# Two graph-attention layers with typed edges, layer norms and residual additions

A Trainium2 kernel in raw Bass, and a series of changes to it. Each change is traced through the code, then its result is given.

`constants` loads the weights, folds the attention vectors into `wa`, and builds the identity, the selector `sel` and the broadcast rows. For each of 16 batches, `general_path` normalises `xs` into `hs`, transposes it into `hT`, and runs eight 128-row tiles of a four-type attention layer, then eight tiles of a four-head, five-type layer. The tensor engine fills `ps_e`, `ps_t` and `ps_o`, the scalar engine copies and exponentiates, the vector engine masks, reduces and normalises, and the sync engine moves `adj_t`, `xs` and `ot`. Order between engines comes from semaphores, most of whose wait values in `general_path` are computed from the loop counters, and `Steps` counts the vector engine's own completed instructions so that it can wait on itself.

## The inputs

The reference program's inputs, by name, type and shape:

~~~text
x: float32 [16, 1024, 256]
adj: int32 [16, 1024, 1024]
L0_gnn_a_0: float32 [256, 1]
L0_gnn_a_1: float32 [256, 1]
L0_gnn_a_2: float32 [256, 1]
L0_gnn_a_3: float32 [256, 1]
L1_gnn_W: float32 [4, 256, 64]
L1_gnn_a_src: float32 [4, 5, 64]
L1_gnn_a_dst: float32 [4, 5, 64]
L1_gnn_bias: float32 [4, 64]
L1_gnn_ln_gamma: float32 [4, 64]
L1_gnn_ln_beta: float32 [4, 64]
~~~

## The kernel

This version passes the check below.

~~~python
from contextlib import ExitStack
import concourse.bass as bass
from concourse import mybir
ALU = mybir.AluOpType
ACT = mybir.ActivationFunctionType
F32 = mybir.dt.float32
BF16 = mybir.dt.bfloat16
I32 = mybir.dt.int32
U8 = mybir.dt.uint8
AX_X = mybir.AxisListType.X
P = 128
B, N, D = 16, 1024, 256
R = N // P
C = D // P
K0 = 4
H, E, T1 = 4, 64, 5
HT = H * T1
WN = D + 2 * HT
LN_EPS = 1e-5
HEAD_EPS = 1e-6
SLOPE0, SLOPE1 = 0.2, 0.01
NEG0, NEG1 = -9000000000000000.0, -1000000000.0
class Steps:
    def __init__(self, eng, sem, start=0):
        self.eng, self.sem, self.start, self.n = eng, sem, start, 0
    def did(self, ins):
        ins.then_inc(self.sem, 1)
        self.n += 1
    def settle(self):
        self.eng.wait_ge(self.sem, self.start + self.n)
def constants(nc, ctx, ins):
    sb = lambda name, shape, dt: ctx.enter_context(nc.sbuf_tensor(name, shape, dt))
    sem = lambda name: ctx.enter_context(nc.semaphore(name))
    k = {
        "ident": sb("ident", [P, P], F32),
        "aT": sb("aT", [P, C, K0], F32),
        "wa": sb("wa", [P, C, WN], F32),
        "sel": sb("sel", [2 * HT, HT, P], F32),
        "bgb": sb("bgb", [P, 3, D], F32),
        "eps": sb("eps", [P, 2], F32),
    }
    ident, aT, wa, sel, bgb, eps = (k[n] for n in ("ident", "aT", "wa", "sel", "bgb", "eps"))
    with ExitStack() as own:
        tb = lambda name, shape, dt: own.enter_context(nc.sbuf_tensor(name, shape, dt))
        pb = lambda name, shape: own.enter_context(nc.psum_tensor(name, shape, F32))
        sm = lambda name: own.enter_context(nc.semaphore(name))
        attn_rows = tb("attn_rows", [2 * HT, E], F32)
        attn_cols = tb("attn_cols", [E, 2 * HT], F32)
        wT = tb("wT", [E, H, D], F32)
        rows = tb("rows", [1, 3, D], F32)
        ones = tb("ones", [1, P], F32)
        ps_wT = pb("ps_wT", [P, 2, 512])
        ps_wa = pb("ps_wa", [P, C, 2 * HT])
        ps_rows = pb("ps_rows", [P, 2, 512])
        ps_at = pb("ps_at", [P, 512])
        w_in, rows_in, attn_in = sm("w_in"), sm("rows_in"), sm("attn_in")
        filled, ident_ready, turned, turned_out, folded, spread = (
            sm(n) for n in ("filled", "ident_ready", "turned", "turned_out", "folded", "spread"))
        block = own.enter_context(nc.Block())
        @block.sync
        def _(sp):
            for h in range(H):
                sp.dma_start(wa[:, :, h * E:(h + 1) * E],
                             ins["L1_gnn_W"][h].rearrange("(c p) e -> p c e", p=P)).then_inc(w_in, 16)
            for k_, name in enumerate(["L0_gnn_a_0", "L0_gnn_a_1", "L0_gnn_a_2", "L0_gnn_a_3"]):
                sp.dma_start(aT[:, :, k_:k_ + 1],
                             ins[name].rearrange("(c p) o -> p c o", p=P),
                             allow_slow_non_contiguous=True).then_inc(w_in, 16)
            sp.wait_ge(w_in, 16 * (H + K0))
        @block.scalar
        def _(act):
            for i, name in enumerate(["L1_gnn_a_src", "L1_gnn_a_dst"]):
                act.dma_start(attn_rows[i * HT:(i + 1) * HT, :],
                              ins[name].rearrange("h t e -> (h t) e")).then_inc(attn_in, 16)
            for i, name in enumerate(["L1_gnn_bias", "L1_gnn_ln_gamma", "L1_gnn_ln_beta"]):
                act.dma_start(rows[:, i, :], ins[name].rearrange("(o h) e -> o (h e)", o=1)).then_inc(rows_in, 16)
            act.wait_ge(rows_in, 48)
        @block.gpsimd
        def _(pool):
            pool.memset(ident[:], 0.0).then_inc(filled, 1)
            pool.memset(sel[:], 0.0).then_inc(filled, 1)
            pool.memset(ones[:], 1.0).then_inc(filled, 1)
            pool.memset(eps[:, 0:1], LN_EPS).then_inc(filled, 1)
            pool.memset(eps[:, 1:2], HEAD_EPS).then_inc(filled, 1)
            pool.wait_ge(filled, 5)
            pool.affine_select(out=ident[:], in_=ident[:], compare_op=ALU.not_equal, fill=1.0, base=0,
                               pattern=[[-1, P]], channel_multiplier=1).then_inc(ident_ready, 1)
            pool.affine_select(out=sel[:], in_=sel[:], compare_op=ALU.not_equal, fill=1.0, base=-HT,
                               pattern=[[-1, HT], [0, P]], channel_multiplier=1).then_inc(ident_ready, 1)
            pool.wait_ge(ident_ready, 2)
        @block.tensor
        def _(pe):
            pe.wait_ge(ident_ready, 2)
            pe.wait_ge(w_in, 16 * (H + K0))
            pe.wait_ge(attn_in, 32)
            for h in range(H):
                for c in range(C):
                    last = pe.transpose(ps_wT[0:E, h // 2, (h % 2) * D + c * P:(h % 2) * D + (c + 1) * P],
                                        wa[:, c, h * E:(h + 1) * E], ident[:])
            last = pe.transpose(ps_at[0:E, 0:2 * HT], attn_rows[:], ident[0:2 * HT, 0:2 * HT])
            last.then_inc(turned, 1)
            pe.wait_ge(rows_in, 48)
            pe.wait_ge(filled, 5)
            flat = rows[:, :, :].rearrange("p a d -> p (a d)")
            pe.matmul(ps_rows[:, 0, :], ones[:], flat[:, 0:512], start=True, stop=True)
            pe.matmul(ps_rows[:, 1, 0:D], ones[:], flat[:, 512:768], start=True, stop=True).then_inc(spread, 1)
            pe.wait_ge(turned_out, 2)
            for c in range(C):
                for h in range(H):
                    for s in range(2):
                        col = s * HT + h * T1
                        last = pe.matmul(ps_wa[:, c, col:col + T1], wT[:, h, c * P:(c + 1) * P],
                                         attn_cols[:, col:col + T1], start=True, stop=True)
            last.then_inc(folded, 1)
        @block.vector
        def _(dve):
            dve.wait_ge(turned, 1)
            dve.tensor_copy(wT[:].rearrange("p (a b) d -> p a (b d)", a=2), ps_wT[0:E, :, :]).then_inc(turned_out, 1)
            dve.tensor_copy(attn_cols[:], ps_at[0:E, 0:2 * HT]).then_inc(turned_out, 1)
            dve.wait_ge(spread, 1)
            flat = bgb[:].rearrange("p a d -> p (a d)")
            dve.tensor_copy(flat[:, 0:512], ps_rows[:, 0, :])
            dve.tensor_copy(flat[:, 512:768], ps_rows[:, 1, 0:D])
            dve.wait_ge(folded, 1)
            dve.tensor_copy(wa[:, :, D:WN], ps_wa[:])
    return k
def general_path(nc, k, ins, out, flag):
    x, adj = ins["x"], ins["adj"]
    ident, aT, wa, sel, bgb, eps = (k[n] for n in ("ident", "aT", "wa", "sel", "bgb", "eps"))
    with ExitStack() as ctx:
        sb = lambda name, shape, dt: ctx.enter_context(nc.sbuf_tensor("g_" + name, shape, dt))
        pb = lambda name, shape: ctx.enter_context(nc.psum_tensor("g_" + name, shape, F32))
        sem = lambda name: ctx.enter_context(nc.semaphore("g_" + name))
        xs = sb("xs", [P, R, D], F32)
        hs = sb("hs", [P, R, D], F32)
        hT = sb("hT", [P, C, N], F32)
        stats = sb("stats", [P, R, 6], F32)
        mv = sb("mv", [P, R, 2], F32)
        sd = sb("sd", [P, R], F32)
        rstd = sb("rstd", [P, R], F32)
        shift = sb("shift", [P, R], F32)
        adj_t = sb("adj_t", [P, N], I32)
        masks = sb("masks", [P, T1 + 1, N], U8)
        lhs = sb("lhs", [P, K0, C, P], F32)
        S = sb("S", [P, N], F32)
        tmp = sb("tmp", [P, N], F32)
        probs = sb("probs", [P, N], F32)
        pT = sb("pT", [P, R, P], F32)
        neg = sb("neg", [P, N], F32)
        nm = sb("nm", [P, 1], F32)
        rs = sb("rs", [P, 1], F32)
        rinv = sb("rinv", [P, 1], F32)
        hw = sb("hw", [P, R, WN], F32)
        hwt = sb("hwt", [P, WN], F32)
        eT = sb("eT", [2 * HT, N], F32)
        dst = sb("dst", [P, HT, N], F32)
        ot = sb("ot", [P, D], F32)
        hst = sb("hst", [P, H, 6], F32)
        hmv = sb("hmv", [P, H, 2], F32)
        hsd = sb("hsd", [P, H], F32)
        hrs = sb("hrs", [P, H], F32)
        ps_e = pb("ps_e", [P, 4, 512])
        ps_t = pb("ps_t", [P, 2, 512])
        ps_o = pb("ps_o", [P, 512])
        x_in, adj_in, masked = sem("x_in"), sem("adj_in"), sem("masked")
        stats_ready, sd_ready, norm_ready, h_ready = sem("stats_ready"), sem("sd_ready"), sem("norm_ready"), sem("h_ready")
        hT_psum, hT_ready = sem("hT_psum"), sem("hT_ready")
        ln_step, t0_step, t1_step = sem("ln_step"), sem("t0_step"), sem("t1_step")
        lhs_ready, e_ready, e_copied, e_used = sem("lhs_ready"), sem("e_ready"), sem("e_copied"), sem("e_used")
        m_ready, p_ready, pt_psum, pt_ready = sem("m_ready"), sem("p_ready"), sem("pt_psum"), sem("pt_ready")
        o_ready, o_used = sem("o_ready"), sem("o_used")
        proj_ready, proj_used, row_ready, row_used = sem("proj_ready"), sem("proj_used"), sem("row_ready"), sem("row_used")
        src_ready, z_ready, z_used = sem("src_ready"), sem("z_ready"), sem("z_used")
        m1_ready, p1_ready, pt1_psum, pt1_ready, o1_ready, o1_used = (
            sem(n) for n in ("m1_ready", "p1_ready", "pt1_psum", "pt1_ready", "o1_ready", "o1_used"))
        hst_ready, hsd_ready, out_ready, out_stored = sem("hst_ready"), sem("hsd_ready"), sem("out_ready"), sem("out_stored")
        idle = sb("idle", [P, 1], F32)
        neg_ready = sem("neg_ready")
        block = ctx.enter_context(nc.Block())
        def stand(signal, value):
            nc.vector.wait_ge(signal, value)
            nc.vector.memset(idle[:], 0.0)
        def guarded(eng, body):
            if flag is None:
                body()
            else:
                need = eng.value_load(flag, min_val=0, max_val=1)
                with eng.If(need > 0):
                    body()
        @block.sync
        def _(sp):
            def body():
                with sp.Fori(0, B) as b:
                    sp.wait_ge(out_stored, b * (16 * R))
                    sp.dma_start(xs[:], x[b, :, :].rearrange("(r p) d -> p r d", p=P)).then_inc(x_in, 16)
                    for layer in range(2):
                        with sp.Fori(0, R) as t:
                            sp.wait_ge(masked, b * (2 * R) + layer * R + t)
                            sp.dma_start(adj_t[:], adj[b, bass.ts(t, P), :]).then_inc(adj_in, 16)
                            if layer:
                                sp.wait_ge(out_ready, b * R + t + 1)
                                sp.dma_start(out[b, bass.ts(t, P), :], ot[:]).then_inc(out_stored, 16)
                sp.wait_ge(out_stored, 16 * R * B)
            guarded(sp, body)
        @block.tensor
        def _(pe):
            def transpose_h(n):
                pe.wait_ge(h_ready, n)
                for r in range(R):
                    for c in range(C):
                        last = pe.transpose(ps_e[:, 2 * c + r // 4, (r % 4) * P:(r % 4 + 1) * P],
                                            hs[:, r, c * P:(c + 1) * P], ident[:])
                last.then_inc(hT_psum, 1)
            def transpose_p():
                for j in range(R):
                    last = pe.transpose(ps_t[:, j // 4, (j % 4) * P:(j % 4 + 1) * P],
                                        probs[:, j * P:(j + 1) * P], ident[:])
                return last
            def body():
                with pe.Fori(0, B) as b:
                    transpose_h(b * 2 + 1)
                    with pe.Fori(0, R) as t:
                        n = b * R + t
                        pe.wait_ge(hT_ready, b * 2 + 1)
                        pe.wait_ge(lhs_ready, n + 1)
                        for q in range(K0):
                            pe.wait_ge(e_used, n * K0 + max(q - 1, 0))
                            for half in range(2):
                                for c in range(C):
                                    last = pe.matmul(ps_e[:, 2 * (q % 2) + half, :], lhs[:, q, c, :],
                                                     hT[:, c, half * 512:(half + 1) * 512],
                                                     start=(c == 0), stop=(c == C - 1))
                            last.then_inc(e_ready, 1)
                        pe.wait_ge(p_ready, n + 1)
                        transpose_p().then_inc(pt_psum, 1)
                        pe.wait_ge(pt_ready, n + 1)
                        for j in range(R):
                            last = pe.matmul(ps_o[:, 0:D], pT[:, j, :], hs[:, j, :],
                                             start=(j == 0), stop=(j == R - 1))
                        last.then_inc(o_ready, 1)
                    transpose_h(b * 2 + 2)
                    pe.wait_ge(hT_ready, b * 2 + 2)
                    for r in range(R):
                        if r >= 4:
                            pe.wait_ge(proj_used, b * R + r - 3)
                        for c in range(C):
                            last = pe.matmul(ps_e[:, r % 4, 0:WN], hT[:, c, r * P:(r + 1) * P], wa[:, c, :],
                                             start=(c == 0), stop=(c == C - 1))
                        last.then_inc(proj_ready, 1)
                    for half in range(2):
                        for c in range(C):
                            last = pe.matmul(ps_t[0:2 * HT, half, :], wa[:, c, D:WN],
                                             hT[:, c, half * 512:(half + 1) * 512],
                                             start=(c == 0), stop=(c == C - 1))
                    last.then_inc(row_ready, 1)
                    pe.wait_ge(row_used, b * (HT + 1) + 1)
                    pe.wait_ge(proj_used, b * R + R)
                    for r in range(HT):
                        if r >= 2:
                            pe.wait_ge(row_used, b * (HT + 1) + r)
                        for half in range(2):
                            last = pe.matmul(ps_e[:, 2 * (r % 2) + half, :], sel[:, r, :],
                                             eT[:, half * 512:(half + 1) * 512], start=True, stop=True)
                        last.then_inc(row_ready, 1)
                    with pe.Fori(0, R) as t:
                        for h in range(H):
                            n = b * (R * H) + t * H + h
                            pe.wait_ge(p1_ready, n + 1)
                            transpose_p().then_inc(pt1_psum, 1)
                            pe.wait_ge(pt1_ready, n + 1)
                            pe.wait_ge(o1_used, b * (R * H) + t * H)
                            for j in range(R):
                                last = pe.matmul(ps_o[:, h * E:(h + 1) * E], pT[:, j, :],
                                                 hw[:, j, h * E:(h + 1) * E], start=(j == 0), stop=(j == R - 1))
                            last.then_inc(o1_ready, 1)
            guarded(pe, body)
        @block.scalar
        def _(act):
            def norm(n):
                act.wait_ge(stats_ready, n)
                act.activation(sd[:], mv[:, :, 1], ACT.Sqrt, bias=eps[:, 0:1]).then_inc(sd_ready, 1)
                act.wait_ge(norm_ready, n)
                for r in range(R):
                    last = act.activation(hs[:, r, :], xs[:, r, :], ACT.Relu,
                                          bias=shift[:, r:r + 1], scale=rstd[:, r:r + 1])
                last.then_inc(h_ready, 1)
            def body():
                with act.Fori(0, B) as b:
                    norm(b * 2 + 1)
                    with act.Fori(0, R) as t:
                        n = b * R + t
                        for q in range(K0):
                            act.wait_ge(e_ready, n * K0 + q + 1)
                            act.wait_ge(e_used, n * K0 + q)
                            act.activation(tmp[:], ps_e[:, 2 * (q % 2):2 * (q % 2) + 2, :].rearrange("p a n -> p (a n)"),
                                           ACT.Copy).then_inc(e_copied, 1)
                        act.wait_ge(m_ready, n + 1)
                        act.activation(probs[:], S[:], ACT.Exp, bias=nm[:], accum_out=rs[:]).then_inc(p_ready, 1)
                        act.wait_ge(pt_psum, n + 1)
                        act.activation(pT[:].rearrange("p j i -> p (j i)"), ps_t[:].rearrange("p a n -> p (a n)"),
                                       ACT.Copy).then_inc(pt_ready, 1)
                    norm(b * 2 + 2)
                    act.wait_ge(row_ready, b * (HT + 1) + 1)
                    act.activation(eT[:], ps_t[0:2 * HT].rearrange("p a n -> p (a n)"), ACT.Copy).then_inc(row_used, 1)
                    for r in range(HT):
                        act.wait_ge(row_ready, b * (HT + 1) + r + 2)
                        act.activation(dst[:, r, :], ps_e[:, 2 * (r % 2):2 * (r % 2) + 2, :].rearrange("p a n -> p (a n)"),
                                       ACT.Copy).then_inc(row_used, 1)
                    act.wait_ge(row_used, b * (HT + 1) + HT + 1)
                    with act.Fori(0, R) as t:
                        act.wait_ge(src_ready, b * R + t + 1)
                        for h in range(H):
                            n = b * (R * H) + t * H + h
                            for q in range(T1):
                                act.wait_ge(z_used, n * T1 + q)
                                col = D + h * T1 + q
                                act.activation(tmp[:], dst[:, h * T1 + q, :], ACT.Identity,
                                               bias=hwt[:, col:col + 1]).then_inc(z_ready, 1)
                            act.wait_ge(m1_ready, n + 1)
                            act.activation(probs[:], S[:], ACT.Exp, bias=nm[:], accum_out=rs[:]).then_inc(p1_ready, 1)
                            act.wait_ge(pt1_psum, n + 1)
                            act.activation(pT[:].rearrange("p j i -> p (j i)"), ps_t[:].rearrange("p a n -> p (a n)"),
                                           ACT.Copy).then_inc(pt1_ready, 1)
                        act.wait_ge(hst_ready, b * R + t + 1)
                        act.activation(hsd[:], hmv[:, :, 1], ACT.Sqrt, bias=eps[:, 1:2]).then_inc(hsd_ready, 1)
            guarded(act, body)
        LN_STEPS, T0_STEPS, T1_STEPS = 2, 3 + K0, 7 + 4 * H
        @block.vector
        def _(dve):
            def norm(n, first):
                s = Steps(dve, ln_step, first)
                for r in range(R):
                    last = dve.bn_stats(stats[:, r, :], xs[:, r, :])
                s.did(last)
                stand(s.sem, s.start + s.n)
                for r in range(R):
                    last = dve.bn_aggr(mv[:, r, :], stats[:, r, :])
                last.then_inc(stats_ready, 1)
                dve.wait_ge(sd_ready, n)
                s.did(dve.reciprocal(rstd[:], sd[:]))
                s.settle()
                dve.scalar_tensor_tensor(shift[:], mv[:, :, 0], -1.0, rstd[:], ALU.mult, ALU.mult).then_inc(norm_ready, 1)
                dve.wait_ge(hT_psum, n)
                for c in range(C):
                    last = dve.tensor_copy(hT[:, c, :], ps_e[:, 2 * c:2 * c + 2, :].rearrange("p a n -> p (a n)"))
                last.then_inc(hT_ready, 1)
                stand(hT_ready, n)
                assert s.n == LN_STEPS
            def body():
                dve.memset(neg[:], NEG1).then_inc(neg_ready, 1)
                dve.wait_ge(neg_ready, 1)
                with dve.Fori(0, B) as b:
                    dve.wait_ge(x_in, b * 16 + 16)
                    norm(b * 2 + 1, b * (2 * LN_STEPS))
                    with dve.Fori(0, R) as t:
                        n = b * R + t
                        s = Steps(dve, t0_step, n * T0_STEPS)
                        for q in range(K0):
                            for c in range(C):
                                last = dve.tensor_scalar(lhs[:, q, c, :], hT[:, c, bass.ts(t, P)],
                                                         aT[:, c, q:q + 1], None, ALU.mult)
                        last.then_inc(lhs_ready, 1)
                        dve.wait_ge(adj_in, b * (32 * R) + t * 16 + 16)
                        for q in range(K0):
                            last = dve.tensor_scalar(masks[:, q, :], adj_t[:], float(q + 1), None, ALU.is_equal)
                        last.then_inc(masked, 1)
                        s.did(dve.memset(S[:], NEG0))
                        s.settle()
                        dve.wait_ge(masked, b * (2 * R) + t + 1)
                        for q in range(K0):
                            dve.wait_ge(e_copied, n * K0 + q + 1)
                            s.did(dve.scalar_tensor_tensor(
                                tmp[:], ps_e[:, 2 * (q % 2):2 * (q % 2) + 2, :].rearrange("p a n -> p (a n)"),
                                SLOPE0, tmp[:], ALU.mult, ALU.max))
                            stand(s.sem, s.start + s.n)
                            dve.copy_predicated(S[:], masks[:, q, :], tmp[:]).then_inc(e_used, 1)
                        dve.wait_ge(e_used, n * K0 + K0)
                        dve.tensor_reduce(nm[:], S[:], AX_X, ALU.max, negate=True).then_inc(m_ready, 1)
                        dve.wait_ge(o_ready, n + 1)
                        s.did(dve.reciprocal(rinv[:], rs[:]))
                        s.settle()
                        s.did(dve.scalar_tensor_tensor(xs[:, bass.ts(t, 1), :].rearrange("p a d -> p (a d)"), ps_o[:, 0:D], rinv[:],
                                                       xs[:, bass.ts(t, 1), :].rearrange("p a d -> p (a d)"), ALU.mult, ALU.add))
                        s.settle()
                        assert s.n == T0_STEPS
                    norm(b * 2 + 2, b * (2 * LN_STEPS) + LN_STEPS)
                    for r in range(R):
                        dve.wait_ge(proj_ready, b * R + r + 1)
                        dve.tensor_copy(hw[:, r, :], ps_e[:, r % 4, 0:WN]).then_inc(proj_used, 1)
                    stand(proj_used, b * R + R)
                    with dve.Fori(0, R) as t:
                        n = b * R + t
                        s = Steps(dve, t1_step, n * T1_STEPS)
                        dve.tensor_copy(hwt[:], hw[:, bass.ts(t, 1), :].rearrange("p a d -> p (a d)")).then_inc(src_ready, 1)
                        dve.wait_ge(src_ready, n + 1)
                        dve.wait_ge(adj_in, b * (32 * R) + t * 16 + (16 * R + 16))
                        for q in range(T1 + 1):
                            last = dve.tensor_scalar(masks[:, q, :], adj_t[:], float(q), None, ALU.is_equal)
                        last.then_inc(masked, 1)
                        dve.wait_ge(masked, b * (2 * R) + t + (R + 1))
                        dve.wait_ge(out_stored, n * 16)
                        for h in range(H):
                            nh = n * H + h
                            s.did(dve.memset(S[:], 0.0))
                            for q in range(T1):
                                dve.wait_ge(z_ready, nh * T1 + q + 1)
                                stand(s.sem, s.start + s.n)
                                dve.copy_predicated(S[:], masks[:, q + 1, :], tmp[:]).then_inc(z_used, 1)
                                dve.wait_ge(z_used, nh * T1 + q + 1)
                            s.did(dve.scalar_tensor_tensor(S[:], S[:], SLOPE1, S[:], ALU.mult, ALU.max))
                            stand(s.sem, s.start + s.n)
                            s.did(dve.copy_predicated(S[:], masks[:, 0, :], neg[:]))
                            s.settle()
                            dve.tensor_reduce(nm[:], S[:], AX_X, ALU.max, negate=True).then_inc(m1_ready, 1)
                            dve.wait_ge(o1_ready, nh + 1)
                            s.did(dve.reciprocal(rinv[:], rs[:]))
                            s.settle()
                            dve.tensor_scalar(ot[:, h * E:(h + 1) * E], ps_o[:, h * E:(h + 1) * E], rinv[:], None,
                                              ALU.mult).then_inc(o1_used, 1)
                        dve.wait_ge(o1_used, n * H + H)
                        s.did(dve.tensor_tensor(ot[:], ot[:], bgb[:, 0, :], ALU.add))
                        s.settle()
                        s.did(dve.scalar_tensor_tensor(ot[:], ot[:], 0.0, hwt[:, 0:D], ALU.max, ALU.add))
                        s.settle()
                        for h in range(H):
                            last = dve.bn_stats(hst[:, h, :], ot[:, h * E:(h + 1) * E])
                        s.did(last)
                        stand(s.sem, s.start + s.n)
                        for h in range(H):
                            last = dve.bn_aggr(hmv[:, h, :], hst[:, h, :])
                        last.then_inc(hst_ready, 1)
                        dve.wait_ge(hsd_ready, n + 1)
                        s.did(dve.reciprocal(hrs[:], hsd[:]))
                        s.settle()
                        for h in range(H):
                            last = dve.tensor_scalar(ot[:, h * E:(h + 1) * E], ot[:, h * E:(h + 1) * E],
                                                     hmv[:, h, 0:1], hrs[:, h:h + 1], ALU.subtract, ALU.mult)
                        s.did(last)
                        s.settle()
                        s.did(dve.tensor_tensor(ot[:], ot[:], bgb[:, 1, :], ALU.mult))
                        s.settle()
                        s.did(dve.tensor_tensor(ot[:], ot[:], bgb[:, 2, :], ALU.add))
                        s.settle()
                        dve.tensor_tensor(ot[:], ot[:], xs[:, bass.ts(t, 1), :].rearrange("p a d -> p (a d)"), ALU.add).then_inc(out_ready, 1)
                        assert s.n == T1_STEPS
            guarded(dve, body)
def program(nc, ins, out):
    with ExitStack() as ctx:
        k = constants(nc, ctx, ins)
        general_path(nc, k, ins, out, None)
_INS = ["x", "adj", "L0_gnn_a_0", "L0_gnn_a_1", "L0_gnn_a_2", "L0_gnn_a_3", "L1_gnn_W", "L1_gnn_a_src",
        "L1_gnn_a_dst", "L1_gnn_bias", "L1_gnn_ln_gamma", "L1_gnn_ln_beta"]
def kernel(**inputs):
    import numpy as _np
    import concourse.bacc as _bacc
    from concourse import mybir as _mybir
    from concourse.bass_utils import run_bass_kernel_spmd as _run
    nc = _bacc.Bacc("TRN2", target_bir_lowering=False, num_devices=1)
    arrays, aps = {}, {}
    for name in _INS:
        a = _np.ascontiguousarray(inputs[name])
        arrays[f"in_{name}"] = a
        aps[name] = nc.dram_tensor(f"in_{name}", a.shape, _mybir.dt.from_np(a.dtype), kind="ExternalInput").ap()
    out = nc.dram_tensor("out_0", (B, N, D), F32, kind="ExternalOutput").ap()
    program(nc, aps, out)
    r = _run(nc, [arrays], core_ids=[0])
    return r.results[0]["out_0"]
~~~

## The check

Each version is built for the chip and then run in the instruction-level simulator with its race detector on. The run must end, and the outputs must be finite and agree with the reference within bounds. A version can fail by a data race (a PSUM bank conflict among them), a semaphore race, a deadlock, NaN or inf, wrong values, a read of memory that it has not written, or a refusal by the build. The simulator fills memory that was never written with NaN and refuses most reads of bytes that still belong to an earlier tile.

## Change 1, to the kernel above

~~~diff
--- before.py
+++ after.py
@@ -191,16 +191,16 @@
         def _(sp):
             def body():
                 with sp.Fori(0, B) as b:
-                    sp.wait_ge(out_stored, b * (16 * R))
+                    sp.wait_ge(out_stored, b * (16 * R) + 1)
                     sp.dma_start(xs[:], x[b, :, :].rearrange("(r p) d -> p r d", p=P)).then_inc(x_in, 16)
                     for layer in range(2):
                         with sp.Fori(0, R) as t:
-                            sp.wait_ge(masked, b * (2 * R) + layer * R + t)
+                            sp.wait_ge(masked, b * (2 * R) + layer * R + t + 1)
                             sp.dma_start(adj_t[:], adj[b, bass.ts(t, P), :]).then_inc(adj_in, 16)
                             if layer:
                                 sp.wait_ge(out_ready, b * R + t + 1)
                                 sp.dma_start(out[b, bass.ts(t, P), :], ot[:]).then_inc(out_stored, 16)
-                sp.wait_ge(out_stored, 16 * R * B)
+                sp.wait_ge(out_stored, 16 * R * B + 1)
             guarded(sp, body)
         @block.tensor
         def _(pe):
@@ -224,7 +224,7 @@
                         pe.wait_ge(hT_ready, b * 2 + 1)
                         pe.wait_ge(lhs_ready, n + 1)
                         for q in range(K0):
-                            pe.wait_ge(e_used, n * K0 + max(q - 1, 0))
+                            pe.wait_ge(e_used, n * K0 + max(q - 1, 0) + 1)
                             for half in range(2):
                                 for c in range(C):
                                     last = pe.matmul(ps_e[:, 2 * (q % 2) + half, :], lhs[:, q, c, :],
@@ -268,7 +268,7 @@
                             pe.wait_ge(p1_ready, n + 1)
                             transpose_p().then_inc(pt1_psum, 1)
                             pe.wait_ge(pt1_ready, n + 1)
-                            pe.wait_ge(o1_used, b * (R * H) + t * H)
+                            pe.wait_ge(o1_used, b * (R * H) + t * H + 1)
                             for j in range(R):
                                 last = pe.matmul(ps_o[:, h * E:(h + 1) * E], pT[:, j, :],
                                                  hw[:, j, h * E:(h + 1) * E], start=(j == 0), stop=(j == R - 1))
@@ -291,7 +291,7 @@
                         n = b * R + t
                         for q in range(K0):
                             act.wait_ge(e_ready, n * K0 + q + 1)
-                            act.wait_ge(e_used, n * K0 + q)
+                            act.wait_ge(e_used, n * K0 + q + 1)
                             act.activation(tmp[:], ps_e[:, 2 * (q % 2):2 * (q % 2) + 2, :].rearrange("p a n -> p (a n)"),
                                            ACT.Copy).then_inc(e_copied, 1)
                         act.wait_ge(m_ready, n + 1)
@@ -312,7 +312,7 @@
                         for h in range(H):
                             n = b * (R * H) + t * H + h
                             for q in range(T1):
-                                act.wait_ge(z_used, n * T1 + q)
+                                act.wait_ge(z_used, n * T1 + q + 1)
                                 col = D + h * T1 + q
                                 act.activation(tmp[:], dst[:, h * T1 + q, :], ACT.Identity,
                                                bias=hwt[:, col:col + 1]).then_inc(z_ready, 1)
@@ -347,6 +347,8 @@
                 stand(hT_ready, n)
                 assert s.n == LN_STEPS
             def body():
+                for free in (masked, e_used, z_used, o1_used, out_stored):
+                    dve.sem_inc(free, 1)
                 dve.memset(neg[:], NEG1).then_inc(neg_ready, 1)
                 dve.wait_ge(neg_ready, 1)
                 with dve.Fori(0, B) as b:
@@ -366,7 +368,7 @@
                         last.then_inc(masked, 1)
                         s.did(dve.memset(S[:], NEG0))
                         s.settle()
-                        dve.wait_ge(masked, b * (2 * R) + t + 1)
+                        dve.wait_ge(masked, b * (2 * R) + t + 1 + 1)
                         for q in range(K0):
                             dve.wait_ge(e_copied, n * K0 + q + 1)
                             s.did(dve.scalar_tensor_tensor(
@@ -374,7 +376,7 @@
                                 SLOPE0, tmp[:], ALU.mult, ALU.max))
                             stand(s.sem, s.start + s.n)
                             dve.copy_predicated(S[:], masks[:, q, :], tmp[:]).then_inc(e_used, 1)
-                        dve.wait_ge(e_used, n * K0 + K0)
+                        dve.wait_ge(e_used, n * K0 + K0 + 1)
                         dve.tensor_reduce(nm[:], S[:], AX_X, ALU.max, negate=True).then_inc(m_ready, 1)
                         dve.wait_ge(o_ready, n + 1)
                         s.did(dve.reciprocal(rinv[:], rs[:]))
~~~

The vector engine adds one to `masked`, `e_used`, `z_used`, `o1_used` and `out_stored` before its loop, and many waits on them rise by one. Two things are to be checked: whether the second layer's vector waits on `masked`, `z_used` and `o1_used` each still cover the instruction they name, and whether `dve.wait_ge(out_stored, n * 16)` implies that the previous store has finished reading `ot`.

`masked` carries one extra count, so `dve.wait_ge(masked, b * (2 * R) + t + (R + 1))` passes before this tile's six compares have signalled. Their readers stay ordered: the memset of `S` runs behind the compares on the vector engine's strict FIFO, and `stand(s.sem, s.start + s.n)` waits for its step before any `dve.copy_predicated`.

For `z_used`, take tile 0, head 0. `act.wait_ge(z_used, n * T1 + q + 1)` holds each `z_ready` behind the previous real copy. After q = 4, `dve.wait_ge(z_used, nh * T1 + q + 1)` asks for 5, which four copies plus the extra count supply. The `SLOPE1` instruction may then read `S` while the fifth copy is still writing it. The Trainium skill (VectorE: DVE Perf Modes) says that program order on this engine does not make such a read safe.

`o1_used` reaches 4 with three heads written, and `dve.wait_ge(out_stored, n * 16)` passes on 16n − 1 store increments, one DMA engine short. The first lies further down tile 0 and the second begins at n = 1, so the race on `S` is met first.

Verdict: it fails with a data race.

Result: the version failed with a data race.

~~~text
RaceCondition: Single-core race (core 0)
READ(g_S) without proper synchronization with prior op WRITE(g_S) which is DVE instruction #301, but this READ is only synchronized with DVE instructions through #299.
Prior Instruction I-1194 : DVE CopyPredicated out=[dt.float32@g_S_set:[[1024, 128], [1, 1024]]] in=[dt.uint8@g_masks_set+5120:[[6144, 128], [1, 1024]], dt.float32@g_tmp_set:[[1024, 128], [1, 1024]]]  update:S[g_z_used]++1
[cut]
~~~

## Change 2, to the kernel above

~~~diff
--- before.py
+++ after.py
@@ -165,7 +165,7 @@
         x_in, adj_in, masked = sem("x_in"), sem("adj_in"), sem("masked")
         stats_ready, sd_ready, norm_ready, h_ready = sem("stats_ready"), sem("sd_ready"), sem("norm_ready"), sem("h_ready")
         hT_psum, hT_ready = sem("hT_psum"), sem("hT_ready")
-        ln_step, t0_step, t1_step = sem("ln_step"), sem("t0_step"), sem("t1_step")
+        ln_step, t0_step, t1_step, pre_step, neg_ready = sem("ln_step"), sem("t0_step"), sem("t1_step"), sem("pre_step"), sem("neg_ready")
         lhs_ready, e_ready, e_copied, e_used = sem("lhs_ready"), sem("e_ready"), sem("e_copied"), sem("e_used")
         m_ready, p_ready, pt_psum, pt_ready = sem("m_ready"), sem("p_ready"), sem("pt_psum"), sem("pt_ready")
         o_ready, o_used = sem("o_ready"), sem("o_used")
@@ -174,12 +174,7 @@
         m1_ready, p1_ready, pt1_psum, pt1_ready, o1_ready, o1_used = (
             sem(n) for n in ("m1_ready", "p1_ready", "pt1_psum", "pt1_ready", "o1_ready", "o1_used"))
         hst_ready, hsd_ready, out_ready, out_stored = sem("hst_ready"), sem("hsd_ready"), sem("out_ready"), sem("out_stored")
-        idle = sb("idle", [P, 1], F32)
-        neg_ready = sem("neg_ready")
         block = ctx.enter_context(nc.Block())
-        def stand(signal, value):
-            nc.vector.wait_ge(signal, value)
-            nc.vector.memset(idle[:], 0.0)
         def guarded(eng, body):
             if flag is None:
                 body()
@@ -219,9 +214,9 @@
             def body():
                 with pe.Fori(0, B) as b:
                     transpose_h(b * 2 + 1)
+                    pe.wait_ge(hT_ready, b * 2 + 1)
                     with pe.Fori(0, R) as t:
                         n = b * R + t
-                        pe.wait_ge(hT_ready, b * 2 + 1)
                         pe.wait_ge(lhs_ready, n + 1)
                         for q in range(K0):
                             pe.wait_ge(e_used, n * K0 + max(q - 1, 0))
@@ -332,7 +327,7 @@
                 for r in range(R):
                     last = dve.bn_stats(stats[:, r, :], xs[:, r, :])
                 s.did(last)
-                stand(s.sem, s.start + s.n)
+                s.settle()
                 for r in range(R):
                     last = dve.bn_aggr(mv[:, r, :], stats[:, r, :])
                 last.then_inc(stats_ready, 1)
@@ -344,7 +339,7 @@
                 for c in range(C):
                     last = dve.tensor_copy(hT[:, c, :], ps_e[:, 2 * c:2 * c + 2, :].rearrange("p a n -> p (a n)"))
                 last.then_inc(hT_ready, 1)
-                stand(hT_ready, n)
+                dve.wait_ge(hT_ready, n)
                 assert s.n == LN_STEPS
             def body():
                 dve.memset(neg[:], NEG1).then_inc(neg_ready, 1)
@@ -372,7 +367,7 @@
                             s.did(dve.scalar_tensor_tensor(
                                 tmp[:], ps_e[:, 2 * (q % 2):2 * (q % 2) + 2, :].rearrange("p a n -> p (a n)"),
                                 SLOPE0, tmp[:], ALU.mult, ALU.max))
-                            stand(s.sem, s.start + s.n)
+                            s.settle()
                             dve.copy_predicated(S[:], masks[:, q, :], tmp[:]).then_inc(e_used, 1)
                         dve.wait_ge(e_used, n * K0 + K0)
                         dve.tensor_reduce(nm[:], S[:], AX_X, ALU.max, negate=True).then_inc(m_ready, 1)
@@ -387,7 +382,7 @@
                     for r in range(R):
                         dve.wait_ge(proj_ready, b * R + r + 1)
                         dve.tensor_copy(hw[:, r, :], ps_e[:, r % 4, 0:WN]).then_inc(proj_used, 1)
-                    stand(proj_used, b * R + R)
+                    dve.wait_ge(proj_used, b * R + R)
                     with dve.Fori(0, R) as t:
                         n = b * R + t
                         s = Steps(dve, t1_step, n * T1_STEPS)
@@ -404,11 +399,11 @@
                             s.did(dve.memset(S[:], 0.0))
                             for q in range(T1):
                                 dve.wait_ge(z_ready, nh * T1 + q + 1)
-                                stand(s.sem, s.start + s.n)
+                                s.settle()
                                 dve.copy_predicated(S[:], masks[:, q + 1, :], tmp[:]).then_inc(z_used, 1)
                                 dve.wait_ge(z_used, nh * T1 + q + 1)
                             s.did(dve.scalar_tensor_tensor(S[:], S[:], SLOPE1, S[:], ALU.mult, ALU.max))
-                            stand(s.sem, s.start + s.n)
+                            s.settle()
                             s.did(dve.copy_predicated(S[:], masks[:, 0, :], neg[:]))
                             s.settle()
                             dve.tensor_reduce(nm[:], S[:], AX_X, ALU.max, negate=True).then_inc(m1_ready, 1)
@@ -425,7 +420,7 @@
                         for h in range(H):
                             last = dve.bn_stats(hst[:, h, :], ot[:, h * E:(h + 1) * E])
                         s.did(last)
-                        stand(s.sem, s.start + s.n)
+                        s.settle()
                         for h in range(H):
                             last = dve.bn_aggr(hmv[:, h, :], hst[:, h, :])
                         last.then_inc(hst_ready, 1)
~~~

The `stand` helper and its `idle` memset give way to plain waits, and the tensor engine's wait on `hT_ready` moves ahead of its first-layer tile loop. Two things are to be checked: whether a plain wait orders each vector read of `stats`, `tmp`, `S`, `hT`, `hw` and `hst` after the writes, and whether the single `hT_ready` wait covers every iteration's matmuls reading `hT`.

An increment attached to a vector instruction fires when that instruction completes, and a wait holds the queue until the count is there. The eighth `bn_stats` takes `ln_step` to `first` + 1, the value `s.settle()` asks for, and the strict FIFO puts the other seven ahead of it; `hst` has the same shape on `t1_step`. Each product in `tmp` takes its own `t0_step` count, four of the tile's seven. The second layer's copies into `S` follow the memset's step and then one another through `z_used`; the `SLOPE1` write is settled. `dve.wait_ge(hT_ready, n)` names the last `hT` copy, and `proj_used` reaches 8b + 8 only with the eighth `hw` copy.

`hT_ready` reaches 2b + 1 once, when both halves of `hT` are copied, and never falls. All eight tiles' matmuls stand behind the single wait. `hT` is rewritten only after `dve.wait_ge(hT_psum, n)` in the next norm, and `transpose_h(b * 2 + 2)` raises that count behind the loop. Matmuls complete in program order, so every read of `hT` in the loop has ended by then.

Verdict: it passes the check.

Result: the version passed the check.

## Change 3, on top of change 2

~~~diff
--- before.py
+++ after.py
@@ -64,8 +64,7 @@
                              ins["L1_gnn_W"][h].rearrange("(c p) e -> p c e", p=P)).then_inc(w_in, 16)
             for k_, name in enumerate(["L0_gnn_a_0", "L0_gnn_a_1", "L0_gnn_a_2", "L0_gnn_a_3"]):
                 sp.dma_start(aT[:, :, k_:k_ + 1],
-                             ins[name].rearrange("(c p) o -> p c o", p=P),
-                             allow_slow_non_contiguous=True).then_inc(w_in, 16)
+                             ins[name].rearrange("(c p) o -> p c o", p=P)).then_inc(w_in, 16)
             sp.wait_ge(w_in, 16 * (H + K0))
         @block.scalar
         def _(act):
@@ -263,7 +262,7 @@
                             pe.wait_ge(p1_ready, n + 1)
                             transpose_p().then_inc(pt1_psum, 1)
                             pe.wait_ge(pt1_ready, n + 1)
-                            pe.wait_ge(o1_used, b * (R * H) + t * H)
+                            pe.wait_ge(o1_used, b * R + t)
                             for j in range(R):
                                 last = pe.matmul(ps_o[:, h * E:(h + 1) * E], pT[:, j, :],
                                                  hw[:, j, h * E:(h + 1) * E], start=(j == 0), stop=(j == R - 1))
@@ -319,7 +318,7 @@
                         act.wait_ge(hst_ready, b * R + t + 1)
                         act.activation(hsd[:], hmv[:, :, 1], ACT.Sqrt, bias=eps[:, 1:2]).then_inc(hsd_ready, 1)
             guarded(act, body)
-        LN_STEPS, T0_STEPS, T1_STEPS = 2, 3 + K0, 7 + 4 * H
+        LN_STEPS, T0_STEPS, T1_STEPS = 3, 3 + K0, 3 + H * (T1 + 5) + 5 + 4
         @block.vector
         def _(dve):
             def norm(n, first):
@@ -338,8 +337,8 @@
                 dve.wait_ge(hT_psum, n)
                 for c in range(C):
                     last = dve.tensor_copy(hT[:, c, :], ps_e[:, 2 * c:2 * c + 2, :].rearrange("p a n -> p (a n)"))
-                last.then_inc(hT_ready, 1)
-                dve.wait_ge(hT_ready, n)
+                s.did(last)
+                s.settle()
                 assert s.n == LN_STEPS
             def body():
                 dve.memset(neg[:], NEG1).then_inc(neg_ready, 1)
@@ -347,6 +346,7 @@
                 with dve.Fori(0, B) as b:
                     dve.wait_ge(x_in, b * 16 + 16)
                     norm(b * 2 + 1, b * (2 * LN_STEPS))
+                    dve.engine_nop().then_inc(hT_ready, 1)
                     with dve.Fori(0, R) as t:
                         n = b * R + t
                         s = Steps(dve, t0_step, n * T0_STEPS)
@@ -379,6 +379,7 @@
                         s.settle()
                         assert s.n == T0_STEPS
                     norm(b * 2 + 2, b * (2 * LN_STEPS) + LN_STEPS)
+                    dve.engine_nop().then_inc(hT_ready, 1)
                     for r in range(R):
                         dve.wait_ge(proj_ready, b * R + r + 1)
                         dve.tensor_copy(hw[:, r, :], ps_e[:, r % 4, 0:WN]).then_inc(proj_used, 1)
@@ -386,8 +387,9 @@
                     with dve.Fori(0, R) as t:
                         n = b * R + t
                         s = Steps(dve, t1_step, n * T1_STEPS)
-                        dve.tensor_copy(hwt[:], hw[:, bass.ts(t, 1), :].rearrange("p a d -> p (a d)")).then_inc(src_ready, 1)
-                        dve.wait_ge(src_ready, n + 1)
+                        s.did(dve.tensor_copy(hwt[:], hw[:, bass.ts(t, 1), :].rearrange("p a d -> p (a d)")))
+                        s.settle()
+                        dve.engine_nop().then_inc(src_ready, 1)
                         dve.wait_ge(adj_in, b * (32 * R) + t * 16 + (16 * R + 16))
                         for q in range(T1 + 1):
                             last = dve.tensor_scalar(masks[:, q, :], adj_t[:], float(q), None, ALU.is_equal)
@@ -410,9 +412,9 @@
                             dve.wait_ge(o1_ready, nh + 1)
                             s.did(dve.reciprocal(rinv[:], rs[:]))
                             s.settle()
-                            dve.tensor_scalar(ot[:, h * E:(h + 1) * E], ps_o[:, h * E:(h + 1) * E], rinv[:], None,
-                                              ALU.mult).then_inc(o1_used, 1)
-                        dve.wait_ge(o1_used, n * H + H)
+                            s.did(dve.tensor_scalar(ot[:, h * E:(h + 1) * E], ps_o[:, h * E:(h + 1) * E], rinv[:], None, ALU.mult))
+                            s.settle()
+                        dve.engine_nop().then_inc(o1_used, 1)
                         s.did(dve.tensor_tensor(ot[:], ot[:], bgb[:, 0, :], ALU.add))
                         s.settle()
                         s.did(dve.scalar_tensor_tensor(ot[:], ot[:], 0.0, hwt[:, 0:D], ALU.max, ALU.add))
@@ -437,7 +439,9 @@
                         s.did(dve.tensor_tensor(ot[:], ot[:], bgb[:, 2, :], ALU.add))
                         s.settle()
                         dve.tensor_tensor(ot[:], ot[:], xs[:, bass.ts(t, 1), :].rearrange("p a d -> p (a d)"), ALU.add).then_inc(out_ready, 1)
-                        assert s.n == T1_STEPS
+                        s.start = s.start + s.n - T1_STEPS if False else s.start
+                        dve.engine_nop().then_inc(t1_step, T1_STEPS - s.n)
+                        assert s.n < T1_STEPS
             guarded(dve, body)
 def program(nc, ins, out):
     with ExitStack() as ctx:
~~~

The `aT` loads drop `allow_slow_non_contiguous=True`, `engine_nop` instructions signal `hT_ready`, `src_ready` and `o1_used`, and `t1_step` is padded to a larger `T1_STEPS`. Two things are to be checked: whether the build accepts the `(c p) o -> p c o` access pattern without that argument, and whether `o1_used`, now raised once per tile, keeps `ps_o` from being overwritten before it is read.

`aT` is `[P, C, K0]` with C = 2 and K0 = 4, so a partition holds eight elements. `aT[:, :, k_:k_ + 1]` takes one element out of each group of four: past its last dimension of size 1, the innermost step is 4 with count 2. Each load is 256 separate four-byte runs, while the `wa` loads above it write runs of 64 elements. A strided last dimension lowers to one descriptor per element, and in this raw Bass kernel `dma_start` refuses that unless it is expressly allowed, as by `allow_slow_non_contiguous=True`. The version it starts from passed it; these four calls do not.

`o1_used` rises once per tile, from an `engine_nop` placed after head 3's scaling has settled, and `pe.wait_ge(o1_used, b * R + t)` asks for the tile's number n, so tile n's matmuls follow every read of tile n − 1. Between heads, `m1_ready` is raised only after the previous head's read of `ps_o` has settled, and `p1_ready` follows from it. That place holds.

`constants` is traced before `general_path`, so the build stops at the first `aT` load.

Verdict: the build refuses it.

Result: the version was refused by the build.

~~~text
ValueError: Your last dimension for aT ap.ap=[[8, 128], [4, 2]] isn't contiguous! This results in O(n) DMAs for 1 element each. Fix or silence with `dma_start(..., allow_slow_non_contiguous=True)` or `with nc.allow_non_contiguous_dma(reason=...)`, which add [1, 1] padding
  line 464, in kernel: program(nc, aps, out)
  line 448, in program: k = constants(nc, ctx, ins)
  line 60, in constants: @block.sync
  line 66, in _: sp.dma_start(aT[:, :, k_:k_ + 1],
~~~

## Change 4, to the kernel above

~~~diff
--- before.py
+++ after.py
@@ -191,11 +191,11 @@
         def _(sp):
             def body():
                 with sp.Fori(0, B) as b:
-                    sp.wait_ge(out_stored, b * (16 * R))
+                    sp.wait_ge(out_stored, b * (16 * R) + 1)
                     sp.dma_start(xs[:], x[b, :, :].rearrange("(r p) d -> p r d", p=P)).then_inc(x_in, 16)
                     for layer in range(2):
                         with sp.Fori(0, R) as t:
-                            sp.wait_ge(masked, b * (2 * R) + layer * R + t)
+                            sp.wait_ge(masked, b * (2 * R) + layer * R + t + 1)
                             sp.dma_start(adj_t[:], adj[b, bass.ts(t, P), :]).then_inc(adj_in, 16)
                             if layer:
                                 sp.wait_ge(out_ready, b * R + t + 1)
@@ -268,7 +268,7 @@
                             pe.wait_ge(p1_ready, n + 1)
                             transpose_p().then_inc(pt1_psum, 1)
                             pe.wait_ge(pt1_ready, n + 1)
-                            pe.wait_ge(o1_used, b * (R * H) + t * H)
+                            pe.wait_ge(o1_used, b * (R * H) + t * H + 1)
                             for j in range(R):
                                 last = pe.matmul(ps_o[:, h * E:(h + 1) * E], pT[:, j, :],
                                                  hw[:, j, h * E:(h + 1) * E], start=(j == 0), stop=(j == R - 1))
@@ -291,7 +291,7 @@
                         n = b * R + t
                         for q in range(K0):
                             act.wait_ge(e_ready, n * K0 + q + 1)
-                            act.wait_ge(e_used, n * K0 + q)
+                            act.wait_ge(e_used, n * K0 + q + 1)
                             act.activation(tmp[:], ps_e[:, 2 * (q % 2):2 * (q % 2) + 2, :].rearrange("p a n -> p (a n)"),
                                            ACT.Copy).then_inc(e_copied, 1)
                         act.wait_ge(m_ready, n + 1)
@@ -312,7 +312,7 @@
                         for h in range(H):
                             n = b * (R * H) + t * H + h
                             for q in range(T1):
-                                act.wait_ge(z_used, n * T1 + q)
+                                act.wait_ge(z_used, n * T1 + q + 1)
                                 col = D + h * T1 + q
                                 act.activation(tmp[:], dst[:, h * T1 + q, :], ACT.Identity,
                                                bias=hwt[:, col:col + 1]).then_inc(z_ready, 1)
@@ -347,6 +347,8 @@
                 stand(hT_ready, n)
                 assert s.n == LN_STEPS
             def body():
+                for free in (masked, e_used, z_used, o1_used, out_stored):
+                    dve.sem_inc(free, 1)
                 dve.memset(neg[:], NEG1).then_inc(neg_ready, 1)
                 dve.wait_ge(neg_ready, 1)
                 with dve.Fori(0, B) as b:
@@ -366,7 +368,7 @@
                         last.then_inc(masked, 1)
                         s.did(dve.memset(S[:], NEG0))
                         s.settle()
-                        dve.wait_ge(masked, b * (2 * R) + t + 1)
+                        dve.wait_ge(masked, b * (2 * R) + t + 1 + 1)
                         for q in range(K0):
                             dve.wait_ge(e_copied, n * K0 + q + 1)
                             s.did(dve.scalar_tensor_tensor(
@@ -374,7 +376,7 @@
                                 SLOPE0, tmp[:], ALU.mult, ALU.max))
                             stand(s.sem, s.start + s.n)
                             dve.copy_predicated(S[:], masks[:, q, :], tmp[:]).then_inc(e_used, 1)
-                        dve.wait_ge(e_used, n * K0 + K0)
+                        dve.wait_ge(e_used, n * K0 + K0 + 1)
                         dve.tensor_reduce(nm[:], S[:], AX_X, ALU.max, negate=True).then_inc(m_ready, 1)
                         dve.wait_ge(o_ready, n + 1)
                         s.did(dve.reciprocal(rinv[:], rs[:]))
@@ -397,8 +399,8 @@
                         for q in range(T1 + 1):
                             last = dve.tensor_scalar(masks[:, q, :], adj_t[:], float(q), None, ALU.is_equal)
                         last.then_inc(masked, 1)
-                        dve.wait_ge(masked, b * (2 * R) + t + (R + 1))
-                        dve.wait_ge(out_stored, n * 16)
+                        dve.wait_ge(masked, b * (2 * R) + t + (R + 1) + 1)
+                        dve.wait_ge(out_stored, n * 16 + 1)
                         for h in range(H):
                             nh = n * H + h
                             s.did(dve.memset(S[:], 0.0))
@@ -406,7 +408,7 @@
                                 dve.wait_ge(z_ready, nh * T1 + q + 1)
                                 stand(s.sem, s.start + s.n)
                                 dve.copy_predicated(S[:], masks[:, q + 1, :], tmp[:]).then_inc(z_used, 1)
-                                dve.wait_ge(z_used, nh * T1 + q + 1)
+                                dve.wait_ge(z_used, nh * T1 + q + 1 + 1)
                             s.did(dve.scalar_tensor_tensor(S[:], S[:], SLOPE1, S[:], ALU.mult, ALU.max))
                             stand(s.sem, s.start + s.n)
                             s.did(dve.copy_predicated(S[:], masks[:, 0, :], neg[:]))
@@ -417,7 +419,7 @@
                             s.settle()
                             dve.tensor_scalar(ot[:, h * E:(h + 1) * E], ps_o[:, h * E:(h + 1) * E], rinv[:], None,
                                               ALU.mult).then_inc(o1_used, 1)
-                        dve.wait_ge(o1_used, n * H + H)
+                        dve.wait_ge(o1_used, n * H + H + 1)
                         s.did(dve.tensor_tensor(ot[:], ot[:], bgb[:, 0, :], ALU.add))
                         s.settle()
                         s.did(dve.scalar_tensor_tensor(ot[:], ot[:], 0.0, hwt[:, 0:D], ALU.max, ALU.add))
~~~

The vector engine adds one to `masked`, `e_used`, `z_used`, `o1_used` and `out_stored` before its loop, and most waits on them rise by one. Two things are to be checked: whether the tensor engine's wait on `e_used` holds each matmul until its half of `ps_e` has been read, and whether the sync engine's last wait on `out_stored` covers the whole final store.

In the first layer, `2 * (q % 2) + half` puts q = 0 and q = 2 in banks 0 and 1 of `ps_e`. At tile 0, `pe.wait_ge(e_used, n * K0 + max(q - 1, 0))` asks for 0, 0, 1 and 2 over the four values of q. `dve.sem_inc(free, 1)` has already put `e_used` at 1 with no `dve.copy_predicated` done, so the wait at q = 2 holds nothing back.

The tensor engine goes from q = 1 straight into q = 2's matmuls. The scalar engine's `ACT.Copy` for q = 0 waits for `e_ready` at 1 and `e_used` at 1, and reads the same banks. No semaphore orders that read against the q = 2 write. The Trainium skill (PSUM — Partial Sum Buffer) states that two engines on one bank and quadrant at once raise a hardware error, with reads returning wrong data.

`sp.wait_ge(out_stored, 16 * R * B)` asks for 2048, which 2047 store increments plus the extra one reach, so one engine's share of the final store is not covered. That second fault lies at the end of batch 15; the conflict on `ps_e` arises in the first tile of batch 0.

Verdict: it fails with a data race.

Result: the version failed with a data race.

~~~text
PsumBankConflict: PSUM bank conflict (core 0): Activation READ(g_ps_e) and the earlier PE WRITE(g_ps_e) both use PSUM bank 0, partitions 0-31, and nothing orders them: the earlier instruction is PE instruction #53 and engine Activation is only synchronized with PE instructions through #47. Two engines may not access one 2048-byte PSUM bank within the same 32-partition quadrant at the same time, reads included and whether or not their bytes overlap (here partitions 0-127 on PE and 0-127 on Activation): the bank is one single-ported RAM per partition and the hardware does not arbitrate. On trn2 the NEFF runs to completion and NRT reports TRAINIUM_NC_ERROR_TYPE_PSUM_COLLISION (NRT_EXEC_COMPLETED_WITH_ERR, code 1004), a colliding read can return corrupted data and a colliding Activation or DVE write is mostly dropped; measured for every pairing of a PE write, an Activation read or write and a DVE read or write in one block, clean across quadrants and across banks. Order the two with a semaphore wait, or put them on different banks. (neuron-cc's scheduler fences such pairs, in a pass concourse does not run; Tile serializes the accesses to each PSUM bank.)
[cut]
~~~

## Change 5, on top of change 2

~~~diff
--- before.py
+++ after.py
@@ -263,7 +263,7 @@
                             pe.wait_ge(p1_ready, n + 1)
                             transpose_p().then_inc(pt1_psum, 1)
                             pe.wait_ge(pt1_ready, n + 1)
-                            pe.wait_ge(o1_used, b * (R * H) + t * H)
+                            pe.wait_ge(o1_used, b * R + t)
                             for j in range(R):
                                 last = pe.matmul(ps_o[:, h * E:(h + 1) * E], pT[:, j, :],
                                                  hw[:, j, h * E:(h + 1) * E], start=(j == 0), stop=(j == R - 1))
@@ -319,7 +319,7 @@
                         act.wait_ge(hst_ready, b * R + t + 1)
                         act.activation(hsd[:], hmv[:, :, 1], ACT.Sqrt, bias=eps[:, 1:2]).then_inc(hsd_ready, 1)
             guarded(act, body)
-        LN_STEPS, T0_STEPS, T1_STEPS = 2, 3 + K0, 7 + 4 * H
+        LN_STEPS, T0_STEPS, T1_STEPS = 3, 3 + K0, 3 + H * (T1 + 5) + 5 + 4
         @block.vector
         def _(dve):
             def norm(n, first):
@@ -338,8 +338,8 @@
                 dve.wait_ge(hT_psum, n)
                 for c in range(C):
                     last = dve.tensor_copy(hT[:, c, :], ps_e[:, 2 * c:2 * c + 2, :].rearrange("p a n -> p (a n)"))
-                last.then_inc(hT_ready, 1)
-                dve.wait_ge(hT_ready, n)
+                s.did(last)
+                s.settle()
                 assert s.n == LN_STEPS
             def body():
                 dve.memset(neg[:], NEG1).then_inc(neg_ready, 1)
@@ -347,6 +347,7 @@
                 with dve.Fori(0, B) as b:
                     dve.wait_ge(x_in, b * 16 + 16)
                     norm(b * 2 + 1, b * (2 * LN_STEPS))
+                    dve.engine_nop().then_inc(hT_ready, 1)
                     with dve.Fori(0, R) as t:
                         n = b * R + t
                         s = Steps(dve, t0_step, n * T0_STEPS)
@@ -379,6 +380,7 @@
                         s.settle()
                         assert s.n == T0_STEPS
                     norm(b * 2 + 2, b * (2 * LN_STEPS) + LN_STEPS)
+                    dve.engine_nop().then_inc(hT_ready, 1)
                     for r in range(R):
                         dve.wait_ge(proj_ready, b * R + r + 1)
                         dve.tensor_copy(hw[:, r, :], ps_e[:, r % 4, 0:WN]).then_inc(proj_used, 1)
@@ -386,8 +388,9 @@
                     with dve.Fori(0, R) as t:
                         n = b * R + t
                         s = Steps(dve, t1_step, n * T1_STEPS)
-                        dve.tensor_copy(hwt[:], hw[:, bass.ts(t, 1), :].rearrange("p a d -> p (a d)")).then_inc(src_ready, 1)
-                        dve.wait_ge(src_ready, n + 1)
+                        s.did(dve.tensor_copy(hwt[:], hw[:, bass.ts(t, 1), :].rearrange("p a d -> p (a d)")))
+                        s.settle()
+                        dve.engine_nop().then_inc(src_ready, 1)
                         dve.wait_ge(adj_in, b * (32 * R) + t * 16 + (16 * R + 16))
                         for q in range(T1 + 1):
                             last = dve.tensor_scalar(masks[:, q, :], adj_t[:], float(q), None, ALU.is_equal)
@@ -410,9 +413,9 @@
                             dve.wait_ge(o1_ready, nh + 1)
                             s.did(dve.reciprocal(rinv[:], rs[:]))
                             s.settle()
-                            dve.tensor_scalar(ot[:, h * E:(h + 1) * E], ps_o[:, h * E:(h + 1) * E], rinv[:], None,
-                                              ALU.mult).then_inc(o1_used, 1)
-                        dve.wait_ge(o1_used, n * H + H)
+                            s.did(dve.tensor_scalar(ot[:, h * E:(h + 1) * E], ps_o[:, h * E:(h + 1) * E], rinv[:], None, ALU.mult))
+                            s.settle()
+                        dve.engine_nop().then_inc(o1_used, 1)
                         s.did(dve.tensor_tensor(ot[:], ot[:], bgb[:, 0, :], ALU.add))
                         s.settle()
                         s.did(dve.scalar_tensor_tensor(ot[:], ot[:], 0.0, hwt[:, 0:D], ALU.max, ALU.add))
@@ -437,7 +440,9 @@
                         s.did(dve.tensor_tensor(ot[:], ot[:], bgb[:, 2, :], ALU.add))
                         s.settle()
                         dve.tensor_tensor(ot[:], ot[:], xs[:, bass.ts(t, 1), :].rearrange("p a d -> p (a d)"), ALU.add).then_inc(out_ready, 1)
-                        assert s.n == T1_STEPS
+                        s.start = s.start + s.n - T1_STEPS if False else s.start
+                        dve.engine_nop().then_inc(t1_step, T1_STEPS - s.n)
+                        assert s.n < T1_STEPS
             guarded(dve, body)
 def program(nc, ins, out):
     with ExitStack() as ctx:
~~~

`engine_nop` instructions now signal `hT_ready`, `src_ready` and `o1_used` after settled steps, and another pads `t1_step` to a larger `T1_STEPS`. Two things are to be checked: whether `t1_step` stands at exactly `n * T1_STEPS` when each second-layer tile begins, and whether `o1_used`, raised once per tile, keeps matmuls into `ps_o` behind the vector engine's reads of it.

`T1_STEPS` is 3 + 4 * 10 + 5 + 4 = 52. A tile counts one step for the copy into `hwt`, five for each of four heads and seven in the tail, 28 in all. The conditional on `s.start` leaves it unchanged, `assert s.n < T1_STEPS` holds, and the closing `engine_nop` adds 24. That nop precedes the next tile's `hwt` copy on the strict FIFO. The first `s.settle()` of tile n asks for 52n + 1, which needs all earlier nops and the copy's own increment, so each settle still names the instruction before it.

`o1_used` rises once per tile, from an `engine_nop` that follows head 3's settled `dve.tensor_scalar`. `pe.wait_ge(o1_used, b * R + t)` asks for the tile's number n, so tile n's matmuls follow all four reads of `ps_o` in tile n − 1.

Inside a tile the heads are ordered by another chain. Head h's read of `ps_o` is settled before head h + 1's `dve.tensor_reduce` raises `m1_ready`; the `ACT.Exp` waits for that, and the matmuls wait for `p1_ready`. No matmul enters the bank while it is being read.

Verdict: it passes the check.

Result: the version passed the check.
